# A change to a kernel

A Trainium2 kernel in raw Bass. Each change is traced through the code before it is run; then its result is given, and at the end why.

## The inputs

The reference program's inputs, by name, type and shape:

~~~text
x: float32 [16, 256, 256]
ctx_1024: float32 [16, 256, 256]
mask_BxS2_if1: int32 [16, 256]
L0_attn_w_qkv: float32 [768, 256]
L0_attn_w_proj: float32 [256, 256]
L0_attn_q_norm_w: float32 [16]
L0_attn_k_norm_w: float32 [16]
L0_xattn_Wq: float32 [256, 256]
L0_xattn_Wk: float32 [256, 256]
L0_xattn_Wv: float32 [256, 256]
L0_xattn_Wo: float32 [256, 256]
L0_ffn_routing_token: float32 [256]
L0_ffn_gamma_l: float32 [256]
L0_ffn_w1_l: float32 [128, 256]
L0_ffn_b1_l: float32 [128]
L0_ffn_w2_l: float32 [256, 128]
L0_ffn_b2_l: float32 [256]
L0_ffn_gamma_h: float32 [256]
L0_ffn_w1_h: float32 [1024, 256]
L0_ffn_b1_h: float32 [1024]
L0_ffn_w2_h: float32 [256, 1024]
L0_ffn_b2_h: float32 [256]
~~~

## The kernel

This version passes the check below. Parts that the changes do not touch are left out, as marked.

~~~python
from contextlib import ExitStack
import numpy as np
import concourse.bass as bass
from concourse import mybir
B, T, D, H = 16, 256, 256, 16
HD = D // H
P = 128
TT = T // P
C = D // P
HC = P // HD
TERMS_Q = (0, 0, 0, 1, 1, 2)
TERMS_K = (0, 1, 2, 0, 1, 0)
NPROD = len(TERMS_Q) * HD
ROW_BIAS = NPROD
ROW_MAX = NPROD + 1
K_MAX = ROW_MAX
K_ALL = ROW_MAX + 3
VW = 32
HG = 4
NG = H // HG
FCH = 9
LIGHT = FCH - 1
BIG = -1e30
NORM_EPS, LN_EPS = 1e-6, 1e-5
def build(nc, io):
    f32, bf16, i32 = mybir.dt.float32, mybir.dt.bfloat16, mybir.dt.int32
    f32r = mybir.dt.float32r
    ALU, ACT, AX = mybir.AluOpType, mybir.ActivationFunctionType, mybir.AxisListType
    ctx = ExitStack()
    with ctx:
        def sb(name, shape, dt=f32):
            return ctx.enter_context(nc.sbuf_tensor(name, shape, dt))
        def sem(name):
            return ctx.enter_context(nc.semaphore(name))
        wqk1 = [sb(f"wqk1{part}", [P, C, 2 * D], f32r) for part in ("high", "low")]
        wv1 = [sb(f"wv1{part}", [P, C, D], f32r) for part in ("high", "low")]
        wo1 = sb("wo1", [P, C, D])
        wq2 = sb("wq2", [P, C, D]); wk2 = sb("wk2", [P, C, D]); wv2 = sb("wv2", [P, C, D])
# ... lines 39 to 44 left out
        ropeC = sb("ropeC", [P, TT, 2, HD]); ropeS = sb("ropeS", [P, TT, 2, HD])
        idf = sb("idf", [P, P]); idb = sb("idb", [P, P], bf16)
        cmask = sb("cmask", [P, 2, P])
        cmaskb = sb("cmaskb", [P, 2, P], bf16)
        maski = sb("maski", [B, T], i32); maskf = sb("maskf", [B, T]); maskb = sb("maskb", [B, T], bf16)
        xT = sb("xT", [P, C, T]); xTp = [sb(f"xT{part}", [P, C, T], f32r) for part in ("high", "low")]
        ctxT = sb("ctxT", [P, C, T]); x1T = sb("x1T", [P, C, T])
        xnh = sb("xnh", [P, C, T], f32r); xnl = sb("xnl", [P, C, T], f32r)
# ... lines 53 to 67 left out
        rest = sb("rest", [P, C * T])
        stk = [None] + [[sb(f"stk{a}{s}", [K_ALL, H, T], bf16) for s in "qk"] for a in (1, 2)]
        va1 = [sb(f"va1{n}", [P, TT, H, VW]) for n in "ab"]; va2 = sb("va2", [P, TT, H, VW])
        mx3 = sb("mx3", [P, H, 3])
        mx2 = sb("mx2", [P, TT, H])
        nm = [None] + [sb(f"nm{a}", [P, TT, H]) for a in (1, 2)]
        nr = [None] + [sb(f"nr{a}", [P, TT, H]) for a in (1, 2)]
        mp = [None] + [sb(f"mp{a}", [P, TT, 3, H], bf16) for a in (1, 2)]
        mT = [None] + [sb(f"mT{a}", [3 * H, T], bf16) for a in (1, 2)]
        pr = sb("pr", [P, 2 * HG, 3 * P])
        oT = [None] + [sb(f"oT{a}", [P, NG, T]) for a in (1, 2)]
        rden = [None] + [sb(f"rden{a}", [P, TT, H]) for a in (1, 2)]
        on = [None] + [sb(f"on{a}", [P, TT, D]) for a in (1, 2)]
        onT = [None] + [sb(f"onT{a}", [P, C, T]) for a in (1, 2)]
        g = sb("g", [P, FCH, T])
        b2 = y[3]
        staged = pr[:, :, :].rearrange("p h t -> p (h t)")
        wqk1raw = staged[:, 0:2 * C * D].rearrange("p (c n) -> p c n", c=C)
        wv1raw = staged[:, 2 * C * D:3 * C * D].rearrange("p (c n) -> p c n", c=C)
        w1raw = g[:, :, :].rearrange("p j t -> p (j t)").rearrange("p (c n) -> p c n", c=C)
        kb = nc.dram_tensor("kb", [B, T], bf16)
        bank = [ctx.enter_context(nc.psum_tensor(f"bank{i}", [P, 512], f32)) for i in range(8)]
        bankb = [bk[:, :].bitcast(bf16) for bk in bank]
        OT_BANK, FFN_BANK = 3, 4
        QK1_BANK, V_BANK = (4, 7), (None, 5, 7)
        X1T_BANK, XNT_BANK = 6, 7
        MAX_BANK = (None, 3, 7)
        TOK_BANK = (None, (6, 7), (5, 7))
        DIM_BANK = (None, 5, 5)
        PROJ_BANK = (None, 6, 7)
        SPLIT_BANK = (None, (5, 6), (6, 5))
        HIDDEN_BANK = (4, 3)
        def two(name):
            return [None, sem(name + "1"), sem(name + "2")]
        s_xhigh = sem("xT_high_ready"); s_xlow = sem("xT_low_ready"); s_whalf = sem("self_weights_halved")
        s_wqk1 = sem("wqk1_loaded"); s_wself = sem("self_weights_loaded"); s_wcross = sem("cross_weights_loaded"); s_wffn = sem("ffn_weights_loaded")
# ... lines 104 to 113 left out
        s_mt = two("maxT_ready"); s_mT = two("maxT_copied"); s_ml = two("max_loaded")
        s_st = two("scoresT_ready"); s_exp = two("exp_ready"); s_prob = two("probs_ready")
        s_pv = two("out_ready"); s_oT = two("outT_copied"); s_ott = two("outtok_ready")
        s_rd = two("dve_rden"); s_on = two("on_ready"); s_ont = two("onT_ready"); s_onT = two("onT_copied")
        s_o = [None, sem("proj1_ready"), sem("proj2_ready"), sem("ffn_ready")]
# ... lines 119 to 127 left out
        s_h = sem("hidden_ready"); s_g = sem("gelu_ready"); s_out = sem("out_stored"); s_warm = sem("exp_table_loaded")
        def wait(eng, s, value):
            if isinstance(value, int) and value <= 0:
                return
            eng.wait_ge(s, value)
        def wait_apart(eng, *waits):
            for s, value in waits:
                wait(eng, s, value)
        def tokens(dram, b):
            return dram[bass.ds(b, 1)].rearrange("o (t p) d -> p (o t) d", p=P)
        def dims(dram, b):
            return dram[bass.ds(b, 1)].rearrange("o (c p) t -> p (o c) t", p=P)
        def first(b):
            return isinstance(b, int) and b == 0
        def starting(b):
            return b == 0
        def live(b):
            return not isinstance(b, int) or 0 <= b < B
        def iterations(step):
            for i in range(-2, B + 4):
                step(i)
        turns = [turn for i in range(B + 1) for turn in (("S", 1, i), ("S", 2, i - 1), ("T", 1, i), ("T", 2, i - 1))
                 if 0 <= turn[2] < B]
        RING = (0, 1, 2)
        def ring_bank(kind, a, b, h):
            return bank[RING[(H * turns.index((kind, a, b)) + h) % len(RING)]]
        def wait_ring(eng, kind, a, b, h):
            tile = H * turns.index((kind, a, b)) + h - len(RING)
            if tile >= 0:
                before, a0, b0 = turns[tile // H]
                eng.wait_ge((s_mx if before == "S" else s_exp)[a0], H * b0 + tile % H + 1)
        def values_of(a, b):
            return va1[b % 2] if a == 1 else va2
        h2 = HD // 2
        def rotate(eng, ops, b):
            for t in range(TT):
                n = TT * b + t
                eng.wait_ge(s_qn, n + 1)
                wait(eng, s_nat[1], 2 * b)
                four = "p (s h f d) -> p s h f d"
                qv = qn[:, t, :].rearrange(four, s=2, h=H, f=2)
# ... lines 169 to 177 left out
                last.then_inc(s_rot, 1)
                eng.wait_ge(s_rot, n + 1)
                for s in range(2):
                    pairs = "p (j c d) -> p j c d"
# ... lines 182 to 187 left out
        def _(sp):
            def load(dst, src, s):
                sp.dma_start(dst, src).then_inc(s, 16)
# ... lines 191 to 199 left out
            def stack_parts(a, b, nth, s):
                terms = (TERMS_Q, TERMS_K)[s]
                for part, ready in ((0, s_hi[a]), (1, s_mid[a]), (2, s_split[a])):
                    sp.wait_ge(ready, 2 * b + nth + 1)
                    for r in range(len(terms)):
                        if terms[r] == part:
                            load(stk[a][s][r * HD:(r + 1) * HD, :, :], nat[a][s][:, part, :], s_stk[a])
            def stacks(a, b):
                wait(sp, s_st[a], H * b)
                if a == 2:
                    if first(b):
                        sp.wait_ge(s_rows, 5)
                    load(stk[2][1][ROW_BIAS:ROW_BIAS + 1, :, :],
                         kb.ap()[bass.ds(b, 1), :].rearrange("o (h t) -> o h t", h=1).to_broadcast([1, H, T]), s_stk[2])
                for nth, s in enumerate((None, (0, 1), (1, 0))[a]):
                    stack_parts(a, b, nth, s)
            def maxima(a, b):
                sp.wait_ge(s_mT[a], b + 1)
                load(stk[a][0][ROW_MAX:ROW_MAX + 3, :, :], mT[a][:, :], s_ml[a])
            def step(i):
                s, c = i, i - 1
                if live(c):
                    stacks(2, c)
                if live(s):
                    wait(sp, s_y[1], s)
                    load(x0[:, :, :], tokens(io["x"], s), s_x0)
                if live(i - 4):
                    sp.wait_ge(s_x[3], TT * (i - 3))
                    load(tokens(io["out"], i - 4), xo[3][:, :, :], s_out)
                if live(s):
                    maxima(1, s)
                if live(i + 3):
                    sp.wait_ge(s_xlow, i + 3)
                    load(xT[:, :, :], dims(io["xT"], i + 3), s_xT)
                if live(s):
                    wait(sp, s_v[2], s)
                    load(ctxT[:, :, :], dims(io["ctxT"], s), s_ctxT)
                if live(c):
                    maxima(2, c)
                if live(i + 1):
                    stacks(1, i + 1)
# ... lines 241 to 243 left out
        def _(pe):
            def mm(out, lhsT, rhs, start, stop, check=False):
                return nc.tensor.matmul(out, lhsT, rhs, start=start, stop=stop, skip_group_check=check)
            def tok_proj(out, src, t, w, lo, n):
                for c in range(C):
                    last = mm(out, src[:, c, t * P:(t + 1) * P], w[:, c, lo:lo + n], c == 0, c == C - 1)
                return last
            def halves_proj(out, src, t, w):
                products = [(x, y, c) for x, y in ((src[0], w[0]), (src[0], w[1]), (src[1], w[0])) for c in range(C)]
                for n, (x, y, c) in enumerate(products):
                    last = mm(out, x[:, c, t * P:(t + 1) * P], y[:, c, :], n == 0, n == len(products) - 1)
                return last
            def dim_proj(out, w, lo, src):
                for c in range(C):
                    last = mm(out, w[:, c, lo:lo + P], src[:, c, :], c == 0, c == C - 1)
                return last
            def four_transposes(k, src):
                for c in range(C):
                    for t in range(TT):
                        last = nc.tensor.transpose(bank[k][:, c * T + t * P:c * T + (t + 1) * P],
                                                   src[:, t, c * P:(c + 1) * P], idf[:, :])
                return last
            def qk1(b, t):
                pe.wait_ge(s_xlow, b + 1)
                wait(pe, s_qn, TT * b)
                if t == 0 and live(b - 5):
                    pe.wait_ge(s_y[3], b - 4)
                if t == 1 and live(b - 2):
                    pe.wait_ge(s_on[1], TT * (b - 1))
                halves_proj(bank[QK1_BANK[t]][:, :], xTp, t, wqk1).then_inc(s_qk1, 1)
            def v1(b):
                if first(b):
                    pe.wait_ge(s_whalf, 4)
                if live(b - 2):
                    pe.wait_ge(s_onT[1], b - 1)
                elif live(b - 1):
                    pe.wait_ge(s_rest[1], 2 * (b - 1) + 1)
                for t in range(TT):
                    last = halves_proj(bank[V_BANK[1]][:, t * D:(t + 1) * D], xTp, t, wv1)
                last.then_inc(s_v[1], 1)
            def transpose_x1(b):
                pe.wait_ge(s_x[1], TT * (b + 1))
                four_transposes(X1T_BANK, xo[1]).then_inc(s_x1t, 1)
            def k2(b):
                if first(b):
                    pe.wait_ge(s_wcross, 16 * N_CROSS)
                pe.wait_ge(s_ctxT, 16 * (b + 1))
                if live(b + 1):
                    pe.wait_ge(s_rest[1], 2 * (b + 1) + 1)
                elif live(b - 2):
                    pe.wait_ge(s_onT[2], b - 1)
                for c in range(C):
                    last = dim_proj(bank[SPLIT_BANK[2][1]][:, c * T:(c + 1) * T], wk2, c * P, ctxT)
                last.then_inc(s_nat[2], 1)
            def v2(b):
                if live(b - 1):
                    pe.wait_ge(s_y[2], b)
                elif live(b + 2):
                    pe.wait_ge(s_qn, TT * (b + 3))
                for t in range(TT):
                    last = tok_proj(bank[V_BANK[2]][:, t * D:(t + 1) * D], ctxT, t, wv2, 0, D)
                last.then_inc(s_v[2], 1)
            def q2(b):
                pe.wait_ge(s_x1T, b + 1)
                for c in range(C):
                    last = dim_proj(bank[SPLIT_BANK[2][0]][:, c * T:(c + 1) * T], wq2, c * P, x1T)
                last.then_inc(s_nat[2], 1)
            def transpose_xn(b):
                pe.wait_ge(s_xn, TT * (b + 1))
                if live(b + 1):
                    pe.wait_ge(s_mT[2], b + 2)
                four_transposes(XNT_BANK, xn).then_inc(s_xnt, 1)
            def hidden(b, j):
                if j == 0:
                    if first(b):
                        pe.wait_ge(s_w1, 1)
                    pe.wait_ge(s_xnT, b + 1)
                    if live(b + 4):
                        pe.wait_ge(s_qn, TT * (b + 4) + 1)
                    else:
                        wait(pe, s_y[3], b)
                elif j == 1:
                    if live(b + 1):
                        pe.wait_ge(s_oT[2], NG * (b + 2))
                    else:
                        wait(pe, s_g, FCH * b)
                else:
                    pe.wait_ge(s_g, FCH * b + j - 1)
                out = bank[HIDDEN_BANK[j % 2]][:, 0:T]
                products = [(w, x, c) for w, x in ((w1h, xnh), (w1h, xnl), (w1l, xnh)) for c in range(C)]
                for n, (w, x, c) in enumerate(products):
                    last = mm(out, w[:, c, j * P:(j + 1) * P], x[:, c, :], n == 0, n == len(products) - 1)
                last.then_inc(s_h, 1)
            def transpose_qk1(b):
# ... lines 338 to 346 left out
            def scores(a, b, h):
# ... lines 348 to 351 left out
                wait_ring(pe, "S", a, b, h)
                out = ring_bank("S", a, b, h)
                q, kk = stk[a]
                on_pe = a in MASKED_ON_PE
                if on_pe:
                    blocks = out[:, 0:3 * P].rearrange("p (k t) -> p k t", k=3)
                    mm(blocks[:, 0:3:2, :], idb[:, :], cmaskb[:, :, :], True, False, True)
                mm(out[:, 0:P], q[0:K_MAX, h, 0:P], kk[0:K_MAX, h, 0:P], not on_pe, not on_pe, True)
                mm(out[:, P:3 * P], q[0:K_MAX, h, P:T], kk[0:K_MAX, h, :], not on_pe, True, True)\
                    .then_inc(s_s[a], 1)
            def transpose_max(a, b):
                pe.wait_ge(s_mp[a], b + 1)
                if a == 2:
                    pe.wait_ge(s_va[2], b + 1)
                else:
                    if live(b - 3):
                        pe.wait_ge(s_g, FCH * (b - 3) + LIGHT)
                    if live(b - 2):
                        pe.wait_ge(s_oT[2], NG * (b - 1))
                    wait(pe, s_oT[1], NG * b)
                for t in range(TT):
                    last = nc.tensor.transpose(bankb[MAX_BANK[a]][0:3 * H, t * P:(t + 1) * P], mp[a][:, t, :, :], idb[:, :])
                last.then_inc(s_mt[a], 1)
            def scores_t(a, b, h):
                if h == 0:
                    pe.wait_ge(s_ml[a], 16 * (b + 1))
                wait_ring(pe, "T", a, b, h)
                out = ring_bank("T", a, b, h)
                q, kk = stk[a]
                mm(out[:, 0:T], kk[0:K_ALL, h, 0:P], q[0:K_ALL, h, :], True, True)
                mm(out[:, T:3 * P], kk[0:K_ALL, h, P:T], q[0:K_ALL, h, P:T], True, True).then_inc(s_st[a], 1)
            def values(a, b, gr):
                pe.wait_ge(s_prob[a], H * b + HG * (gr + 1))
                if gr == 0:
                    pe.wait_ge(s_va[a], b + 1)
                    if a == 1:
                        pe.wait_ge(s_mT[1], b + 1)
                    elif live(b + 1):
                        pe.wait_ge(s_oT[1], NG * (b + 2))
                    elif live(b - 2):
                        pe.wait_ge(s_g, FCH * (b - 1))
                else:
                    pe.wait_ge(s_oT[a], NG * b + gr)
                v = values_of(a, b)
                for key in range(2):
                    for j in range(HG):
                        h = HG * gr + j
                        out = bank[OT_BANK][VW * j:VW * (j + 1), :]
                        if key == 0:
                            mm(out[:, 0:T], v[:, 0, h, :], pr[:, h % (2 * HG), 0:T], True, False, True)
                        else:
                            last = mm(out[:, P:T], v[:, 1, h, :], pr[:, h % (2 * HG), T:3 * P], False, True, True)
                last.then_inc(s_pv[a], 1)
            def out_tokens(a, b):
                pe.wait_ge(s_oT[a], NG * (b + 1))
                for t in range(TT):
                    if a == 1 and t == 0:
                        if live(b + 1):
                            pe.wait_ge(s_rest[1], 2 * (b + 2))
                        else:
                            pe.wait_ge(s_rest[2], 2 * b)
                    elif a == 1:
                        if live(b - 2):
                            pe.wait_ge(s_xnT, b - 1)
                        elif live(b - 1):
                            pe.wait_ge(s_mT[2], b)
                        elif live(b + 1):
                            pe.wait_ge(s_qn, TT * (b + 2))
                    elif t == 0:
                        if live(b + 3):
                            pe.wait_ge(s_va[1], b + 4)
                        elif live(b + 1):
                            pe.wait_ge(s_onT[1], b + 2)
                        else:
                            wait(pe, s_onT[2], b)
                    else:
                        if live(b + 3):
                            pe.wait_ge(s_qn, TT * (b + 4))
                        elif live(b + 1):
                            pe.wait_ge(s_on[1], TT * (b + 2))
                        else:
                            wait(pe, s_xnT, b)
                    for gr in range(NG):
                        last = nc.tensor.transpose(bank[TOK_BANK[a][t]][:, gr * P:(gr + 1) * P],
                                                   oT[a][:, gr, t * P:(t + 1) * P], idf[:, :])
                    last.then_inc(s_ott[a], 1)
            def out_dims(a, b):
                pe.wait_ge(s_on[a], TT * (b + 1))
                if a == 1:
                    pe.wait_ge(s_rest[2], 2 * b + 1)
                four_transposes(DIM_BANK[a], on[a]).then_inc(s_ont[a], 1)
            def out_proj(a, b):
                if first(b):
                    pe.wait_ge(s_wcross, 16 * N_CROSS)
                pe.wait_ge(s_onT[a], b + 1)
                for t in range(TT):
                    last = tok_proj(bank[PROJ_BANK[a]][:, t * D:(t + 1) * D], onT[a], t, (None, wo1, wo2)[a], 0, D)
                last.then_inc(s_o[a], 1)
            def ffn_out(b, t, j):
                if t == 0 and j == 0:
                    pe.wait_ge(s_g, FCH * (b + 1))
                last = mm(bank[FFN_BANK][:, t * D:(t + 1) * D], g[:, j, t * P:(t + 1) * P], w2[:, j, :],
                          j == 0, j == FCH - 1)
                if t == TT - 1 and j == FCH - 1:
                    last.then_inc(s_o[3], 1)
            def phase(heads, others):
                for h in range(H + 1):
                    for other in others.get(h, []):
                        other()
                    if heads and h < H:
                        heads(h)
            def step(i):
                s, c, f, l = i, i - 1, i - 2, i - 3
                others = {}
                def add(at, fn, *args):
                    others.setdefault(at, []).append(lambda: fn(*args))
                if live(c):
                    add(X1T_AT, transpose_x1, c)
                if live(f):
                    add(OUT2_AT[0], values, 2, f, NG - 1)
                if live(c):
                    add(Q2_AT, q2, c)
                if live(f):
                    add(OUT2_AT[1], out_tokens, 2, f)
                    add(OUT2_AT[2], out_dims, 2, f)
                    add(OUT2_AT[3], out_proj, 2, f)
                if live(l):
                    for j in range(FCH):
                        add(HIDDEN_AT[j], hidden, l, j)
                phase((lambda h: scores(1, s, h)) if live(s) else None, others)
                others = {}
                if live(i + 1):
# ... lines 484 to 488 left out
                if live(l):
                    for j in range(FCH):
                        add(FFN0_AT[j], ffn_out, l, 0, j)
                phase((lambda h: scores(2, c, h)) if live(c) else None, others)
                others = {}
                if live(c):
                    add(MAX2_AT, transpose_max, 2, c)
                if live(f):
                    add(XNT_AT, transpose_xn, f)
                if live(l):
                    for j in range(FCH):
                        add(FFN1_AT[j], ffn_out, l, 1, j)
                if live(s):
                    for gr in range(NG - 1):
                        add(HG * gr + VALUES_AFTER, values, 1, s, gr)
                phase((lambda h: scores_t(1, s, h)) if live(s) else None, others)
                others = {}
                if live(s):
                    add(K2_AT, k2, s)
                    add(OUT1_AT[0], values, 1, s, NG - 1)
                if live(i + 2):
                    add(QK1_AT[0], qk1, i + 2, 0)
                if live(s):
                    add(OUT1_AT[1], out_tokens, 1, s)
                    add(OUT1_AT[2], out_dims, 1, s)
                if live(i + 2):
                    add(QK1_AT[1], qk1, i + 2, 1)
                if live(s):
                    add(OUT1_AT[3], out_proj, 1, s)
                if live(i + 2):
                    add(V1_AT, v1, i + 2)
                if live(c):
                    for gr in range(NG - 1):
                        add(HG * gr + VALUES_AFTER, values, 2, c, gr)
                phase((lambda h: scores_t(2, c, h)) if live(c) else None, others)
            pe.wait_ge(s_whalf, 2)
            pe.wait_ge(s_const, 1)
            iterations(step)
        @block.scalar
        def _(act):
            def copy(out, in_):
                return nc.scalar.activation(out, in_, ACT.Copy)
            def copy_v(a, b):
                act.wait_ge(s_v[a], b + 1)
                wait(act, s_pv[a], NG * (b - 1) if a == 1 else NG * b)
                copy(values_of(a, b)[:, :, :, 0:HD], bank[V_BANK[a]][:, :].rearrange("p (t h d) -> p t h d", t=TT, h=H))\
                    .then_inc(s_va[a], 1)
            def copy_dims(dst, k):
                return copy(dst[:, :, :], bank[k][:, :].rearrange("p (c t) -> p c t", c=C))
            def copy_out(a, b):
                act.wait_ge(s_ont[a], b + 1)
                wait(act, s_o[a], b)
                copy_dims(onT[a], DIM_BANK[a]).then_inc(s_onT[a], 1)
            def copy_group(a, b, gr):
                act.wait_ge(s_pv[a], NG * b + gr + 1)
                wait(act, s_ott[a], TT * b)
                copy(oT[a][:, gr, :], bank[OT_BANK][:, 0:T]).then_inc(s_oT[a], 1)
            def copy_x1(b):
                act.wait_ge(s_x1t, b + 1)
                wait(act, s_nat[2], 2 * b)
                copy_dims(x1T, X1T_BANK).then_inc(s_x1T, 1)
            def copy_xn(b):
                act.wait_ge(s_xnt, b + 1)
                wait(act, s_h, FCH * b)
                copy_dims(xnh, XNT_BANK).then_inc(s_xnhigh, 1)
            def high_x(b):
                act.wait_ge(s_xT, 16 * (b + 1))
                wait(act, s_v[1], b)
                copy(xTp[0][:, :, :], xT[:, :, :]).then_inc(s_xhigh, 1)
            def exponential(a, b, h):
                act.wait_ge(s_st[a], H * b + h + 1)
                if h >= 2 * HG:
                    act.wait_ge(s_pv[a], NG * b + h // HG - 1)
                elif a == 1:
                    wait(act, s_pv[2], NG * (b - 1) - 2 + h // HG + 1)
                    wait(act, s_pv[1], NG * b)
                elif live(b + 1):
                    act.wait_ge(s_pv[1], NG * (b + 1) + 3 + h // HG)
                else:
                    act.wait_ge(s_pv[2], NG * (b - 1) + 3 + h // HG)
                nc.scalar.activation(pr[:, h % (2 * HG), :], ring_bank("T", a, b, h)[:, 0:3 * P], ACT.Exp, scale=HD ** -0.5)\
                    .then_inc(s_exp[a], 1)
            def gelu(b, j):
                act.wait_ge(s_h, FCH * b + j + 1)
                if j == 0:
                    if first(b):
                        act.wait_ge(s_wffn, 16 * N_FFN)
                        act.wait_ge(s_w1, 1)
                    wait(act, s_o[3], b)
                nc.scalar.activation(g[:, j, :], bank[HIDDEN_BANK[j % 2]][:, 0:T], ACT.Gelu, bias=b1[:, j:j + 1])\
                    .then_inc(s_g, 1)
            def load_ffn():
                load(w1raw[:, :, 0:LIGHT * P], io["w1h"].rearrange(chunks, p=P), s_wffn)
                load(w1raw[:, :, LIGHT * P:FCH * P], io["w1l"].rearrange(chunks, p=P), s_wffn)
                load(w2[:, 0:LIGHT, :], io["w2h"].rearrange(chunks, p=P), s_wffn)
                load(w2[:, LIGHT, :], io["w2l"], s_wffn)
                load(b1[:, 0:LIGHT], io["b1h"], s_wffn)
                load(b1[:, LIGHT:FCH], io["b1l"], s_wffn)
                load(gam[:, :, :], io["gam"], s_wffn)
                load(b2[:, :, :], io["b2"].rearrange("(o s) d -> o s d", o=1).to_broadcast([P, 2, D]), s_wffn)
            def step(i):
                s, c, f, l = i, i - 1, i - 2, i - 3
                if live(f):
                    copy_group(2, f, NG - 2)
                if live(c):
                    copy_x1(c)
                if live(f):
                    copy_group(2, f, NG - 1)
                if live(c):
                    high_part(2, c, 0, 1)
                for j in range(FCH):
                    if j == COPY2_AT and live(f):
                        copy_out(2, f)
                    if live(l):
                        gelu(l, j)
                wait(act, s_warm, i + 2)
                nc.scalar.activation(warm[:, :], minus_half[:, 0:1], ACT.Exp).then_inc(s_warm, 1)
                if live(i + 1):
                    high_part(1, i + 1, 0, 0)
                    high_part(1, i + 1, 1, 1)
                if live(c):
                    copy_v(2, c)
                if live(i + 2):
                    high_x(i + 2)
                for h in range(H):
                    if live(s):
                        if h % HG == 0 and h >= 2 * HG:
                            copy_group(1, s, h // HG - 2)
                        exponential(1, s, h)
                    if h == COPY_XN_AT and live(f):
                        copy_xn(f)
                if first(i):
                    load_ffn()
                for h in range(H):
                    if live(s):
                        if h == COPY1_AT[0]:
                            copy_group(1, s, NG - 2)
                        if h == COPY1_AT[1]:
                            high_part(2, s, 1, 0)
                        if h == COPY1_AT[2]:
                            copy_group(1, s, NG - 1)
                        if h == COPY1_AT[3]:
                            copy_out(1, s)
                    for t in range(TT):
                        if h == SQ_AT[t] and live(i + 2):
                            squares(i + 2, t)
                    if live(c):
                        if h % HG == 0 and h >= 2 * HG:
                            copy_group(2, c, h // HG - 2)
                        exponential(2, c, h)
                    if h == COPY_V1_AT and live(i + 2):
                        copy_v(1, i + 2)
            def squares(b, t):
                act.wait_ge(s_qk1, TT * b + t + 1)
                wait(act, s_ss, TT * b)
                wait(act, s_rope, TT * b)
                nc.scalar.activation(sq[:, t, :], bank[QK1_BANK[t]][:, :], ACT.Square).then_inc(s_sq, 1)
            def high_part(a, b, s, nth):
                act.wait_ge(s_nat[a], 2 * b + nth + 1)
                wait(act, s_stk[a], 16 * NSTK[a] * b)
                copy(nat[a][s][:, 0, :], bank[SPLIT_BANK[a][s]][:, :]).then_inc(s_hi[a], 1)
            def load(dst, src, s):
                act.dma_start(dst, src).then_inc(s, 16)
# ... lines 652 to 657 left out
        def _(dve):
            V = nc.vector
            def split(a, b, s, nth):
                dve.wait_ge(s_hi[a], 2 * b + nth + 1)
                n = nat[a][s]
                if nth == 1:
                    dve.wait_ge(s_split[a], 2 * b + 1)
                elif a == 1:
                    wait(dve, s_split[2], 2 * (b - 1))
                elif live(b + 1):
                    dve.wait_ge(s_split[1], 2 * (b + 2))
                else:
                    dve.wait_ge(s_split[2], 2 * b)
                V.tensor_tensor(rest[:, :], bank[SPLIT_BANK[a][s]][:, :], n[:, 0, :], ALU.subtract)\
                    .then_inc(s_rest[a], 1)
                dve.wait_ge(s_rest[a], 2 * b + nth + 1)
# ... lines 674 to 677 left out
            def maxima(a, b, between):
                for h in range(H):
# ... lines 680 to 683 left out
                    if a in MASKED_ON_PE:
                        V.tensor_reduce(mx3[:, h, :], scored[:, 0:3 * P].rearrange("p (k t) -> p k t", k=3),
                                        AX.X, ALU.max, negate=True).then_inc(s_mx[a], 1)
                        continue
                    for t, lo, hi in ((0, 0, P), (1, P, 3 * P)):
# ... lines 689 to 709 left out
            def max_t(a, b):
                dve.wait_ge(s_mt[a], b + 1)
                wait(dve, s_ml[a], 16 * b)
                V.tensor_copy(mT[a][:, :], bankb[MAX_BANK[a]][0:3 * H, 0:T]).then_inc(s_mT[a], 1)
            def normalise_heads(a, b):
                for t in range(TT):
                    dve.wait_ge(s_ott[a], TT * b + t + 1)
                    o = bank[TOK_BANK[a][t]][:, :].rearrange("p (h w) -> p h w", w=VW)
                    V.reciprocal(rden[a][:, t, :], o[:, :, HD]).then_inc(s_rd[a], 1)
# ... lines 719 to 723 left out
            def add_residual(a, b, k, resid):
                dve.wait_ge(s_o[a], b + 1)
                wait(dve, s_x[a], TT * b)
                V.tensor_tensor(y[a][:, :, :], bank[k][:, :].rearrange("p (t d) -> p t d", t=TT), resid[:, :, :], ALU.add)\
                    .then_inc(s_y[a], 1)
# ... lines 729 to 750 left out
            def norm2(b):
                V.tensor_tensor(part2[:, :], mv[2][:, :, 1], rstd[2][:, :], ALU.mult).then_inc(s_p2, 1)
                dve.wait_ge(s_p2, b + 1)
                V.scalar_tensor_tensor(out=ss2[:, :], in0=part2[:, :], scalar=float(D), in1=rstd[2][:, :],
                                       op0=ALU.mult, op1=ALU.mult).then_inc(s_ss2, 1)
                dve.wait_ge(s_ss2, b + 1)
                wait(dve, s_sc2, b)
                V.tensor_scalar(ssm[:, :], ss2[:, :], 1e-24, None, ALU.max).then_inc(s_ssm, 1)
            def scale2(b):
                dve.wait_ge(s_sc2, b + 1)
                wait(dve, s_xnt, b)
                dve.wait_ge(s_x[2], TT * (b + 1))
                for t in range(TT):
                    V.tensor_scalar(xn[:, t, :], xo[2][:, t, :], rr2[:, t:t + 1], None, ALU.mult).then_inc(s_xn, 1)
# ... lines 765 to 788 left out
            def scale_qk(b, t):
                dve.wait_ge(s_new, NEWTON * (b + 1))
                wait(dve, s_rope, TT * b)
                V.tensor_tensor(qn[:, t, :].rearrange("p (h d) -> p h d", d=HD),
                                bank[QK1_BANK[t]][:, :].rearrange("p (h d) -> p h d", d=HD),
                                rr[:, t, :].rearrange("p (h o) -> p h o", o=1).to_broadcast([P, 2 * H, HD]),
                                ALU.mult).then_inc(s_qn, 1)
# ... lines 796 to 807 left out
            def low_xn(b):
                dve.wait_ge(s_xnhigh, b + 1)
                wait(dve, s_h, FCH * b)
                V.tensor_tensor(xnl[:, :, :], bank[XNT_BANK][:, :].rearrange("p (c t) -> p c t", c=C),
                                xnh[:, :, :].bitcast(f32), ALU.subtract).then_inc(s_xnT, 1)
# ... lines 813 to 816 left out
                def scaled(t):
                    if live(i + 1):
                        scale_qk(i + 1, t)
                def normalise_cross():
                    if live(f):
                        normalise_heads(2, f)
                def split_cross_q():
                    if live(c):
                        split(2, c, 0, 1)
# ... lines 826 to 836 left out
                def residual_cross():
                    if live(f):
                        dve.wait_ge(s_x1c, f + 1)
                        add_residual(2, f, PROJ_BANK[2], x1c)
                def max_rows():
                    if live(s):
                        max_t(1, s)
                def statistics_cross():
                    if live(f):
                        statistics(2, f)
# ... lines 847 to 892 left out
            def rows(a, s, lo, hi, value):
                V.memset(stk[a][s][lo:hi, :, :].bitcast(f32), value).then_inc(s_rows, 1)
            def more_rows():
                rows(2, 1, ROW_BIAS, K_ALL, two_ones)
                rows(2, 0, ROW_BIAS, ROW_BIAS + 1, two_ones)
            rows(1, 1, ROW_BIAS, K_ALL, two_ones)
            rows(1, 0, ROW_BIAS, ROW_BIAS + 1, two_ones)
            def halves(raw, parts, count):
                V.tensor_copy(parts[0][:, :, :], raw).then_inc(s_whalf, 1)
                dve.wait_ge(s_whalf, count + 1)
                V.tensor_tensor(parts[1][:, :, :], raw, parts[0][:, :, :].bitcast(f32), ALU.subtract).then_inc(s_whalf, 1)
# ... lines 904 to 925 left out
        def _(pool):
            G = nc.gpsimd
            def power(out, base, done, ready, b):
                pool.wait_ge(ready, b + 1)
                w = out.shape[-1]
                G.tensor_tensor(out, base, minus_half[:, 0:w], ALU.pow)\
                    .then_inc(done, 1)
            def mask_probs(a, b, between):
                for h in range(H):
                    if h in between:
                        between[h]()
                    wait_apart(pool, (s_exp[a], H * b + h + 1))
                    slot = pr[:, h % (2 * HG), :].rearrange("p (k t) -> p k t", t=P)[:, 0:3:2, :]
                    G.affine_select(out=slot, in_=slot, compare_op=ALU.is_ge, fill=0.0, base=0,
                                    pattern=[[0, 2], [1, P]], channel_multiplier=-1).then_inc(s_prob[a], 1)
            def step(i):
                s, c, f, l = i, i - 1, i - 2, i - 3
                if first(i):
                    pool.wait_ge(s_table, TT * 2 * 4)
                if live(i + 1) and not starting(i + 1):
                    rotate(pool, G, i + 1)
                if live(l):
                    if first(l):
                        pool.wait_ge(s_scaled, N_SCALED)
                    pool.wait_ge(s_x[2], TT * (l + 1))
                    wait(pool, s_y[3], l)
                    G.tensor_tensor(x2b[:, :, :], xo[2][:, :, :],
                                    b2sum[:, :].rearrange("p (o d) -> p o d", o=1).to_broadcast([P, TT, D]),
                                    ALU.add).then_inc(s_x2b, 1)
                if live(i + 2):
                    pool.wait_ge(s_xhigh, i + 3)
                    wait(pool, s_v[1], i + 2)
                    G.tensor_tensor(xTp[1][:, :, :], xT[:, :, :], xTp[0][:, :, :].bitcast(f32), ALU.subtract)\
                        .then_inc(s_xlow, 1)
                if live(c):
                    pool.wait_ge(s_x[1], TT * (c + 1))
                    wait(pool, s_y[2], c)
                    G.tensor_copy(x1c[:, :, :], xo[1][:, :, :]).then_inc(s_x1c, 1)
                if live(f):
                    power(rstd[2][:, :], ve[2][:, :], s_rs[2], s_ve[2], f)
                roots = {}
                if live(f):
                    roots[RR2_AT] = lambda: power(rr2[:, :], ssm[:, :], s_sc2, s_ssm, f)
                if live(s):
                    mask_probs(1, s, roots)
                else:
                    for h in sorted(roots):
                        roots[h]()
                roots = {}
                if live(l):
                    roots[RSTD3_AT] = lambda: power(rstd[3][:, :], ve[3][:, :], s_rs[3], s_ve[3], l)
                if live(s):
                    roots[RSTD1_AT] = lambda: power(rstd[1][:, :], ve[1][:, :], s_rs[1], s_ve[1], s)
                if live(c):
                    mask_probs(2, c, roots)
                else:
                    for h in sorted(roots):
                        roots[h]()
            for m in (idf, idb):
                G.memset(m[:, :], 0.0).then_inc(s_pool, 1)
            G.memset(minus_half[:, :], -0.5)
# ... lines 987 to 990 left out
            pool.wait_ge(s_pool, 6)
            for m in (idf, idb):
                G.affine_select(out=m[:, :], in_=m[:, :], compare_op=ALU.not_equal, fill=1.0, base=0,
                                pattern=[[-1, P]], channel_multiplier=1)
            for diag, n in ((cmask[:, 1, :], 1), (cmaskb[:, :, :], 2)):
                G.affine_select(out=diag, in_=diag, compare_op=ALU.is_ge, fill=BIG, base=0,
                                pattern=[[0, 2], [-1, P]][2 - n:], channel_multiplier=1)
            for v in (*va1, va2):
                last = G.memset(v[:, :, :, HD:HD + 1], 1.0)
            last.then_inc(s_const, 1)
            iterations(step)
MASKED_ON_PE = (1, 2)
VALUES_AFTER = 7
X1T_AT, OUT2_AT, Q2_AT = 1, (3, 5, 10, 12), 4
HIDDEN_AT = (6, 7, 8, 10, 11, 13, 14, 15, 16)
QKT_AT, MAX1_AT, V2_AT = 2, 4, 6
FFN0_AT = (3, 5, 7, 8, 9, 10, 11, 12, 13)
MAX2_AT, XNT_AT = 5, 12
FFN1_AT = (0, 1, 2, 3, 4, 6, 8, 9, 10)
K2_AT, OUT1_AT, QK1_AT, V1_AT = 1, (2, 4, 8, 10), (3, 9), 13
COPY2_AT, COPY_XN_AT, COPY_V1_AT = 4, 13, 15
COPY1_AT, SQ_AT = (0, 3, 3, 9), (5, 10)
QN_AT, NORM2_AT, SPLITQ_AT, RESID2_AT, MAXT_AT, STAT2_AT = (1, 2), 7, 5, 1, 3, 6
RR2_AT, RSTD3_AT, RSTD1_AT = 5, 3, 13
NSTK = (None, 2 * len(TERMS_Q), 2 * len(TERMS_Q) + 1)
NEWTON = 3 + 3 * 3
N_SELF, N_CROSS, N_FFN = 3, 5, 8
N_SCALED = 2 * C + 1
def kernel(**inputs):
# ... lines 1020 to 1027 left out
    def by_pairs(w):
        return w.reshape(D, HC, C, HD).transpose(0, 2, 3, 1).reshape(D, D)
    arrays = {
        "x": a["x"], "xT": a["x"].transpose(0, 2, 1), "ctxT": a["ctx_1024"].transpose(0, 2, 1),
# ... lines 1032 to 1040 left out
    }
    nc = _bacc.Bacc("TRN2", target_bir_lowering=False, num_devices=1)
    feed, io = {}, {}
    for name, value in arrays.items():
        value = _np.ascontiguousarray(value)
        feed[f"in_{name}"] = value
        io[name] = nc.dram_tensor(f"in_{name}", value.shape, _mybir.dt.from_np(value.dtype), kind="ExternalInput").ap()
    io["out"] = nc.dram_tensor("out_x", (B, T, D), _mybir.dt.float32, kind="ExternalOutput").ap()
# ... lines 1049 to 1052 left out
~~~

## The check

Each version is built for the chip and then run in the instruction-level simulator with its race detector on. The run must end, and the outputs must be finite and agree with the reference within bounds. A version can fail by a data race, a semaphore race, a deadlock, NaN or inf, wrong values, a read of memory that it has not written, or a refusal by the build. The simulator fills memory that was never written with NaN and refuses most reads of bytes that still belong to an earlier tile. The race detector takes semaphore waits and drains, with what follows from them, as order. Queue order serves between TensorE's matmuls and transposes, except in the row-tile case below; on another engine it does not order a compute instruction's write after an earlier compute instruction's read, whatever the distance. It also counts as data races, when nothing orders them, two engines on one PSUM bank and 32-partition quadrant, reads included; two matmuls from different row tiles of one tiling mode into one bank and quadrant; and two Pool instructions in which different Q7 cores both read or both write the same 16 partitions, the cores being counted from each operand's start partition. A wait on an engine's compute instruction covers its earlier compute instructions. Most reads of SBUF or PSUM bytes last written under another tensor's name are refused, padding included.

## Change 1, to the kernel above

~~~diff
--- before.py
+++ after.py
@@ -18,6 +18,8 @@
 VW = 32
 HG = 4
 NG = H // HG
+GH = 2
+SLOTS = 12
 FCH = 9
 LIGHT = FCH - 1
 BIG = -1e30
@@ -74,8 +76,8 @@
         nr = [None] + [sb(f"nr{a}", [P, TT, H]) for a in (1, 2)]
         mp = [None] + [sb(f"mp{a}", [P, TT, 3, H], bf16) for a in (1, 2)]
         mT = [None] + [sb(f"mT{a}", [3 * H, T], bf16) for a in (1, 2)]
-        pr = sb("pr", [P, 2 * HG, 3 * P])
-        oT = [None] + [sb(f"oT{a}", [P, NG, T]) for a in (1, 2)]
+        pr = sb("pr", [P, SLOTS, 3 * P])
+        oT = sb("oT", [P, NG, T])
         rden = [None] + [sb(f"rden{a}", [P, TT, H]) for a in (1, 2)]
         on = [None] + [sb(f"on{a}", [P, TT, D]) for a in (1, 2)]
         onT = [None] + [sb(f"onT{a}", [P, C, T]) for a in (1, 2)]
@@ -148,6 +150,7 @@
                 step(i)
         turns = [turn for i in range(B + 1) for turn in (("S", 1, i), ("S", 2, i - 1), ("T", 1, i), ("T", 2, i - 1))
                  if 0 <= turn[2] < B]
+        turns_t = [turn[1:] for turn in turns if turn[0] == "T"]
         RING = (0, 1, 2)
         def ring_bank(kind, a, b, h):
             return bank[RING[(H * turns.index((kind, a, b)) + h) % len(RING)]]
@@ -156,6 +159,13 @@
             if tile >= 0:
                 before, a0, b0 = turns[tile // H]
                 eng.wait_ge((s_mx if before == "S" else s_exp)[a0], H * b0 + tile % H + 1)
+        def slot(a, b, h):
+            return pr[:, (H * turns_t.index((a, b)) + h) % SLOTS, :]
+        def wait_slot(eng, a, b, h):
+            tile = H * turns_t.index((a, b)) + h - SLOTS
+            if tile >= 0:
+                a0, b0 = turns_t[tile // H]
+                eng.wait_ge(s_pv[a0], GH * b0 + tile % H // (H // GH) + 1)
         def values_of(a, b):
             return va1[b % 2] if a == 1 else va2
         h2 = HD // 2
@@ -324,7 +334,7 @@
                         wait(pe, s_y[3], b)
                 elif j == 1:
                     if live(b + 1):
-                        pe.wait_ge(s_oT[2], NG * (b + 2))
+                        pe.wait_ge(s_oT[2], GH * (b + 2))
                     else:
                         wait(pe, s_g, FCH * b)
                 else:
@@ -367,8 +377,8 @@
                     if live(b - 3):
                         pe.wait_ge(s_g, FCH * (b - 3) + LIGHT)
                     if live(b - 2):
-                        pe.wait_ge(s_oT[2], NG * (b - 1))
-                    wait(pe, s_oT[1], NG * b)
+                        pe.wait_ge(s_oT[2], GH * (b - 1))
+                    wait(pe, s_oT[1], GH * b)
                 for t in range(TT):
                     last = nc.tensor.transpose(bankb[MAX_BANK[a]][0:3 * H, t * P:(t + 1) * P], mp[a][:, t, :, :], idb[:, :])
                 last.then_inc(s_mt[a], 1)
@@ -380,30 +390,31 @@
                 q, kk = stk[a]
                 mm(out[:, 0:T], kk[0:K_ALL, h, 0:P], q[0:K_ALL, h, :], True, True)
                 mm(out[:, T:3 * P], kk[0:K_ALL, h, P:T], q[0:K_ALL, h, P:T], True, True).then_inc(s_st[a], 1)
-            def values(a, b, gr):
-                pe.wait_ge(s_prob[a], H * b + HG * (gr + 1))
-                if gr == 0:
+            def values(a, b, part):
+                pe.wait_ge(s_prob[a], H * b + H // GH * (part + 1))
+                if part == 0:
                     pe.wait_ge(s_va[a], b + 1)
                     if a == 1:
                         pe.wait_ge(s_mT[1], b + 1)
                     elif live(b + 1):
-                        pe.wait_ge(s_oT[1], NG * (b + 2))
+                        pe.wait_ge(s_oT[1], GH * (b + 2))
                     elif live(b - 2):
                         pe.wait_ge(s_g, FCH * (b - 1))
                 else:
-                    pe.wait_ge(s_oT[a], NG * b + gr)
+                    pe.wait_ge(s_oT[a], GH * b + part)
                 v = values_of(a, b)
-                for key in range(2):
-                    for j in range(HG):
-                        h = HG * gr + j
-                        out = bank[OT_BANK][VW * j:VW * (j + 1), :]
-                        if key == 0:
-                            mm(out[:, 0:T], v[:, 0, h, :], pr[:, h % (2 * HG), 0:T], True, False, True)
-                        else:
-                            last = mm(out[:, P:T], v[:, 1, h, :], pr[:, h % (2 * HG), T:3 * P], False, True, True)
+                for gr in range(NG // GH):
+                    for key in range(2):
+                        for j in range(HG):
+                            h = H // GH * part + HG * gr + j
+                            out = bank[OT_BANK][VW * j:VW * (j + 1), gr * T:(gr + 1) * T]
+                            if key == 0:
+                                mm(out, v[:, 0, h, :], slot(a, b, h)[:, 0:T], True, False, True)
+                            else:
+                                last = mm(out[:, P:T], v[:, 1, h, :], slot(a, b, h)[:, T:3 * P], False, True, True)
                 last.then_inc(s_pv[a], 1)
             def out_tokens(a, b):
-                pe.wait_ge(s_oT[a], NG * (b + 1))
+                pe.wait_ge(s_oT[a], GH * (b + 1))
                 for t in range(TT):
                     if a == 1 and t == 0:
                         if live(b + 1):
@@ -433,7 +444,7 @@
                             wait(pe, s_xnT, b)
                     for gr in range(NG):
                         last = nc.tensor.transpose(bank[TOK_BANK[a][t]][:, gr * P:(gr + 1) * P],
-                                                   oT[a][:, gr, t * P:(t + 1) * P], idf[:, :])
+                                                   oT[:, gr, t * P:(t + 1) * P], idf[:, :])
                     last.then_inc(s_ott[a], 1)
             def out_dims(a, b):
                 pe.wait_ge(s_on[a], TT * (b + 1))
@@ -468,7 +479,7 @@
                 if live(c):
                     add(X1T_AT, transpose_x1, c)
                 if live(f):
-                    add(OUT2_AT[0], values, 2, f, NG - 1)
+                    add(OUT2_AT[0], values, 2, f, 1)
                 if live(c):
                     add(Q2_AT, q2, c)
                 if live(f):
@@ -499,13 +510,12 @@
                     for j in range(FCH):
                         add(FFN1_AT[j], ffn_out, l, 1, j)
                 if live(s):
-                    for gr in range(NG - 1):
-                        add(HG * gr + VALUES_AFTER, values, 1, s, gr)
+                    add(VALUES_AFTER[0], values, 1, s, 0)
                 phase((lambda h: scores_t(1, s, h)) if live(s) else None, others)
                 others = {}
                 if live(s):
                     add(K2_AT, k2, s)
-                    add(OUT1_AT[0], values, 1, s, NG - 1)
+                    add(OUT1_AT[0], values, 1, s, 1)
                 if live(i + 2):
                     add(QK1_AT[0], qk1, i + 2, 0)
                 if live(s):
@@ -518,8 +528,7 @@
                 if live(i + 2):
                     add(V1_AT, v1, i + 2)
                 if live(c):
-                    for gr in range(NG - 1):
-                        add(HG * gr + VALUES_AFTER, values, 2, c, gr)
+                    add(VALUES_AFTER[1], values, 2, c, 0)
                 phase((lambda h: scores_t(2, c, h)) if live(c) else None, others)
             pe.wait_ge(s_whalf, 2)
             pe.wait_ge(s_const, 1)
@@ -530,7 +539,7 @@
                 return nc.scalar.activation(out, in_, ACT.Copy)
             def copy_v(a, b):
                 act.wait_ge(s_v[a], b + 1)
-                wait(act, s_pv[a], NG * (b - 1) if a == 1 else NG * b)
+                wait(act, s_pv[a], GH * (b - 1) if a == 1 else GH * b)
                 copy(values_of(a, b)[:, :, :, 0:HD], bank[V_BANK[a]][:, :].rearrange("p (t h d) -> p t h d", t=TT, h=H))\
                     .then_inc(s_va[a], 1)
             def copy_dims(dst, k):
@@ -539,10 +548,16 @@
                 act.wait_ge(s_ont[a], b + 1)
                 wait(act, s_o[a], b)
                 copy_dims(onT[a], DIM_BANK[a]).then_inc(s_onT[a], 1)
-            def copy_group(a, b, gr):
-                act.wait_ge(s_pv[a], NG * b + gr + 1)
-                wait(act, s_ott[a], TT * b)
-                copy(oT[a][:, gr, :], bank[OT_BANK][:, 0:T]).then_inc(s_oT[a], 1)
+            def copy_part(a, b, part):
+                act.wait_ge(s_pv[a], GH * b + part + 1)
+                if a == 1:
+                    wait(act, s_ott[2], TT * (b - 1))
+                    wait(act, s_ott[1], TT * b)
+                else:
+                    wait(act, s_ott[2], TT * b)
+                    wait(act, s_ott[1], TT * (b + 2) if live(b + 1) else TT * B)
+                groups = slice(part * (NG // GH), (part + 1) * (NG // GH))
+                copy(oT[:, groups, :], bank[OT_BANK][:, :].rearrange("p (g t) -> p g t", g=NG // GH)).then_inc(s_oT[a], 1)
             def copy_x1(b):
                 act.wait_ge(s_x1t, b + 1)
                 wait(act, s_nat[2], 2 * b)
@@ -557,16 +572,8 @@
                 copy(xTp[0][:, :, :], xT[:, :, :]).then_inc(s_xhigh, 1)
             def exponential(a, b, h):
                 act.wait_ge(s_st[a], H * b + h + 1)
-                if h >= 2 * HG:
-                    act.wait_ge(s_pv[a], NG * b + h // HG - 1)
-                elif a == 1:
-                    wait(act, s_pv[2], NG * (b - 1) - 2 + h // HG + 1)
-                    wait(act, s_pv[1], NG * b)
-                elif live(b + 1):
-                    act.wait_ge(s_pv[1], NG * (b + 1) + 3 + h // HG)
-                else:
-                    act.wait_ge(s_pv[2], NG * (b - 1) + 3 + h // HG)
-                nc.scalar.activation(pr[:, h % (2 * HG), :], ring_bank("T", a, b, h)[:, 0:3 * P], ACT.Exp, scale=HD ** -0.5)\
+                wait_slot(act, a, b, h)
+                nc.scalar.activation(slot(a, b, h), ring_bank("T", a, b, h)[:, 0:3 * P], ACT.Exp, scale=HD ** -0.5)\
                     .then_inc(s_exp[a], 1)
             def gelu(b, j):
                 act.wait_ge(s_h, FCH * b + j + 1)
@@ -588,12 +595,10 @@
                 load(b2[:, :, :], io["b2"].rearrange("(o s) d -> o s d", o=1).to_broadcast([P, 2, D]), s_wffn)
             def step(i):
                 s, c, f, l = i, i - 1, i - 2, i - 3
-                if live(f):
-                    copy_group(2, f, NG - 2)
                 if live(c):
                     copy_x1(c)
                 if live(f):
-                    copy_group(2, f, NG - 1)
+                    copy_part(2, f, 1)
                 if live(c):
                     high_part(2, c, 0, 1)
                 for j in range(FCH):
@@ -612,8 +617,8 @@
                     high_x(i + 2)
                 for h in range(H):
                     if live(s):
-                        if h % HG == 0 and h >= 2 * HG:
-                            copy_group(1, s, h // HG - 2)
+                        if h == COPY_HALF_AT[0]:
+                            copy_part(1, s, 0)
                         exponential(1, s, h)
                     if h == COPY_XN_AT and live(f):
                         copy_xn(f)
@@ -621,20 +626,18 @@
                     load_ffn()
                 for h in range(H):
                     if live(s):
-                        if h == COPY1_AT[0]:
-                            copy_group(1, s, NG - 2)
                         if h == COPY1_AT[1]:
                             high_part(2, s, 1, 0)
                         if h == COPY1_AT[2]:
-                            copy_group(1, s, NG - 1)
+                            copy_part(1, s, 1)
                         if h == COPY1_AT[3]:
                             copy_out(1, s)
                     for t in range(TT):
                         if h == SQ_AT[t] and live(i + 2):
                             squares(i + 2, t)
                     if live(c):
-                        if h % HG == 0 and h >= 2 * HG:
-                            copy_group(2, c, h // HG - 2)
+                        if h == COPY_HALF_AT[1]:
+                            copy_part(2, c, 0)
                         exponential(2, c, h)
                     if h == COPY_V1_AT and live(i + 2):
                         copy_v(1, i + 2)
@@ -935,8 +938,8 @@
                     if h in between:
                         between[h]()
                     wait_apart(pool, (s_exp[a], H * b + h + 1))
-                    slot = pr[:, h % (2 * HG), :].rearrange("p (k t) -> p k t", t=P)[:, 0:3:2, :]
-                    G.affine_select(out=slot, in_=slot, compare_op=ALU.is_ge, fill=0.0, base=0,
+                    diagonal = slot(a, b, h).rearrange("p (k t) -> p k t", t=P)[:, 0:3:2, :]
+                    G.affine_select(out=diagonal, in_=diagonal, compare_op=ALU.is_ge, fill=0.0, base=0,
                                     pattern=[[0, 2], [1, P]], channel_multiplier=-1).then_inc(s_prob[a], 1)
             def step(i):
                 s, c, f, l = i, i - 1, i - 2, i - 3
@@ -1000,7 +1003,7 @@
             last.then_inc(s_const, 1)
             iterations(step)
 MASKED_ON_PE = (1, 2)
-VALUES_AFTER = 7
+VALUES_AFTER, COPY_HALF_AT = (11, 11), (14, 13)
 X1T_AT, OUT2_AT, Q2_AT = 1, (3, 5, 10, 12), 4
 HIDDEN_AT = (6, 7, 8, 10, 11, 13, 14, 15, 16)
 QKT_AT, MAX1_AT, V2_AT = 2, 4, 6
~~~

### Trace

1. The hunks, in order.
   - Constants GH=2 and SLOTS=12 are added.
   - `pr` grows from 8 to 12 slots; the two `oT` tiles become one.
   - `turns_t`, `slot` and `wait_slot` are new: `pr` index and `s_pv` waits.
   - `hidden` and `transpose_max`: `s_oT` counts go from NG to GH (bank 3).
   - `values`: two groups per bank fill, 512 columns of bank 3.
   - `out_tokens`: shared `oT`, GH count.
   - PE `step`: two `values` calls per turn, at (11, 11) and at 2 or 3.
   - `copy_v`: `s_pv` counts. `copy_group` becomes `copy_part`, with waits on both `s_ott`.
   - `exponential`: `wait_slot` replaces four hand-made waits.
   - ACT `step`: copies move to heads 14, 3, 13 and to the step start.
   - Pool: `diagonal` replaces the local name `slot`.

2. Legality and names. `turn[1:]` gives (a, b), which is what `turns_t.index((a, b))` looks up. In `mask_probs` the local name is now `diagonal`, so it does not shadow the function. `H // GH * part` is 8·part. No printed line still calls `copy_group`; `COPY1_AT[0]` is merely unused. ACT reads a PSUM bank as [P, 2, 256] fp32 and writes SBUF, which is legal.

3. Space. `pr` goes from 12288 to 18432 bytes per partition (+6144); one `oT` of 4096 goes away. Net growth is 2048 bytes. With tensor declarations left out the total cannot be formed.

4. Does packing two groups into bank 3 lose sums? Part 0, gr=0: key 0 writes quadrant j, columns 0:256 with start; key 1 adds on columns 128:256 with stop. Only then does gr=1 start on columns 256:512. The Trainium skill's PSUM page says a starting matmul clears the written-bits of the whole bank in that quadrant, not the data. By then gr=0 needs no further add, and gr=1's key 1 meets bits that its own key 0 set. The `gr` loop outside `key` closes this. Width is exactly 512 fp32, one bank, and all four quadrants are written before the copy reads 128 partitions.

5. Do the indices agree? h = 8·part + 4·gr + j. The copy puts bank columns gr·256 into `oT` group 2·part+gr, which is h//4. `out_tokens` transposes group by group, as before. Correct.

6. `pr` reuse. `turns_t` is (1,0),(1,1),(2,0),(1,2),(2,1),…,(1,15),(2,14),(2,15), the order in which ACT issues exponentials.
   - Step 0, (1,0): tiles 0–11 have no wait. Head 12 replaces head 0: `s_pv[1] >= 1`, the part holding heads 0–7.
   - Middle step, (1,s): h=0 replaces (2,s-2) head 4, wanting 2(s-2)+1; h=4 replaces head 8, wanting 2(s-2)+2; h=12 replaces own head 0, wanting 2s+1.
   - Last, (2,15): h=0 replaces (2,14) head 4, wanting 29; h=4 wants 30; h=12 wants 31.
   The matmuls of each part waited on `s_prob`, hence on Pool's mask and ACT's exponential, so a reached `s_pv` orders all earlier users. Pool and PE both call the same `slot`. The initial weights staged in `pr` occupy 1536 elements, slots 0–3, as before; their reads by `halves` precede the `s_whalf` counts PE waits on (2 at its start, 4 in `v1(0)`), and the first exponential waits on PE's later `s_st`.

7. Do the ring of twelve and the queues deadlock? Third phase: `values(1,s,0)` is issued before `scores_t` head 11 and needs prob of heads 0–7, whose scores are already issued. `scores_t` 11 needs exponential 8; exponential 12 needs `values(1,s,0)`, already ahead of it. ACT's `copy_part(1,s,0)` before exponential 14 feeds `values(1,s,1)` in the next phase. `copy_xn` after head 13 needs `transpose_xn` at PE place 12, after place 11. No cycle.
   Fourth phase: `values(1,s,1)` at place 2 needs prob of all 16 heads and that copy. Exponentials (2,c,0..3) need only part 0; head 4 onward needs part 1, already issued. `copy_part(1,s,1)` at ACT head 3 lets `out_tokens(1,s)` at place 4 run.

8. Does moving `values(2,c,0)` to 11, behind `out_proj(1,s)` at 10, close a loop? `out_proj` wants `copy_out(1,s)`, ACT head 9, ahead of exponential 9. That wants `out_dims` at PE place 8, which wants `s_on[1]` from DVE after `out_tokens`, and `s_rest[2]` after `high_part` at ACT head 3. Exponentials up to 11 do not need `values(2,c,0)`; exponential 12 does, and place 11 needs prob of heads 0–7 only. `squares` at ACT head 10 wants `qk1` at place 9, also ahead. The printed waits have no cycle. DVE's interleaving in `step` is left out, so its side is not decided here.

9. Shared `oT`: can one stream's copy overwrite groups the other still needs?
   - `copy_part(1,s,0)`: `s_ott[2] >= 2(s-1)`, meaning `out_tokens(2,s-2)` complete. That ran in PE's first phase of this step.
   - `copy_part(2,c,0)`: `s_ott[1] >= 2(c+2) = 2(s+1)`, so `out_tokens(1,s)` has read everything; PE issues it at place 4, ACT waits at head 13.
   - `copy_part(2,f,1)` next step: `s_ott[1] >= 2(f+2)`, satisfied by the previous step's `out_tokens(1,c)`.
   - Next `copy_part(1,s+1,0)`: `s_ott[2] >= 2s`, `out_tokens(2,s-1)` complete.
   - Tail c=15: the wait is 32, all of stream 1. First: c=0 wants `s_ott[1] >= 4`, `out_tokens(1,1)`, in step 1.
   Every overwrite is ordered after the read, and every wait is for something issued earlier in the chain.

10. Bank 3 tenants.
   - `values(2,f,1)` at place 3; copied before `hidden(l,1)`, which wants `s_oT[2] >= 2(l+2)`, i.e. f complete.
   - `transpose_max(1,s)` wants gelu 8 of l, so j=7 has been read, plus `s_oT[2] >= 2(s-1)`.
   - `values(1,s,0)` wants `s_mT[1] >= s+1`; part 1 wants `s_oT[1] >= 2s+1`.
   - `values(2,c,0)` wants `s_oT[1] >= 2(c+2)`. At c=15 it takes `s_g >= 126`, all gelus of item 13, and `hidden(13,1)` had itself waited on `s_oT[2] >= 30`.
   The bank is never written by PE while ACT or DVE reads it.

11. Value buffers. `copy_v(1,b)` wants `s_pv[1] >= 2(b-1)`, all of item b-2, the last user of `va1[b%2]`. `copy_v(2,b)` wants 2b. Removed waits in `exponential` all served slot reuse, replaced in step 6; the removed early `copy_group` calls have their counts gone with them.

12. Weighing. No printed place yields a fault. The riskiest new access is stream 2 writing the single `oT` while stream 1 might still be transposing it; `wait(act, s_ott[1], TT * (b + 2) if live(b + 1) else TT * B)` closes it. What remains open is 2 KiB of space and an unseen NG count in left-out lines. The forecast is a pass.

Verdict before the run: it passes the check (chance of passing: 86 in 100).

### Result

The version passed the check. It also gave the right result on a Trainium2 chip.

## Why change 1 passed

A near version deadlocked:

~~~text
DeadlockException: Deadlock detected!
simulate(): machine quiescent with 45 timeline(s) still parked — deadlock:
  core 0 I-1189: parked on SemWait { wait: SyncWait { sync_type: semaphore, id: 198, ant_name: Some("x1T_copied"), wait_mode: sem_ge_imm, wait_value: Some(1), wait_reg: None }, receive_overhead_ns: 29 }
  core 0 I-12056: parked on SemWait { wait: SyncWait { sync_type: semaphore, id: 142, ant_name: Some("scores_ready1"), wait_mode: sem_ge_imm, wait_value: Some(21), wait_reg: None }, receive_overhead_ns: 7 }
~~~

From that version to this one:

~~~diff
--- before.py
+++ after.py
@@ -540,5 +540,5 @@
             def copy_v(a, b):
                 act.wait_ge(s_v[a], b + 1)
-                wait(act, s_pv[a], NG * (b - 1) if a == 1 else NG * b)
+                wait(act, s_pv[a], GH * (b - 1) if a == 1 else GH * b)
                 copy(values_of(a, b)[:, :, :, 0:HD], bank[V_BANK[a]][:, :].rearrange("p (t h d) -> p t h d", t=TT, h=H))\
                     .then_inc(s_va[a], 1)
~~~

The easiest break is a count left in the old unit. `values` now increments `s_pv` GH = 2 times per item, not NG = 4, so each wait on it must count in twos. `copy_v` does so with `GH * (b - 1) if a == 1 else GH * b`.

The near version differs in that line alone. ACT calls `copy_v(1, i + 2)` at head 15 of the last loop of a step. At i = 0, b = 2, it asks `s_pv[1]` for 4·1 = 4. Item 0 gives 2, and the next increment comes from `values(1, 1, 0)` in step 1. ACT therefore stays in step 0 and never issues step 1's `copy_x1(0)`.

The message fits. PE parks in `q2(0)` on `x1T_copied` >= 1, at place 4 of step 1. Heads 0 to 3 of `scores(1, 1, h)` are already issued, so that count is 16 + 4 = 20, and a waiter for 21 (likely DVE's `maxima`) parks too. ACT's own entry is not among the printed lines.

With GH the wait is 2, met by `values(1, 0, 1)` in step 0; the last, b = 15, asks 28, which items 0 to 13 give. The rule, from the code, is that an in-order queue may wait only for increments that do not depend on its own later instructions.

The trace in hindsight. Steps 6 to 10 carry the pass: slot reuse, queue order, the shared `oT` and bank 3 recount correctly. Step 11 has the right `copy_v` counts, 2(b-1) and 2b, but tests only that the value buffers are free, not that ACT can reach those counts where it waits; that is the risk the near run shows.

One false count, in step 1: "replaces four hand-made waits". The removed code holds five wait calls in four branches, since the `a == 1` branch has two.

Step 8 left DVE's interleaving open because those lines are left out. The pass settles that for this version, along with step 12's doubts about space and an unseen NG count. The chip run was reported separately and gave the right result.

To carry over. When a change alters how many times per item a semaphore is incremented, recompute every wait on it, and check at its first nonzero trip that the count is reachable before the waiting queue must issue its next step.
